# A change to a kernel

A Trainium2 kernel in Tile for eight cores. Each change is traced through the code before it is run; then its result is given, and at the end why.

## The inputs

From the reference program:

~~~python
kernel_name = 'mk_adaln_attn_ffn_d1_seqx_r8_8c3dda'
~~~

The reference program's inputs, by name, type and shape, before any split over the cores:

~~~text
x: bfloat16 [8, 256, 128]
cond_8: bfloat16 [8, 8]
L0_cond_skill_gate: bfloat16 [8, 128, 512]
L0_cond_skill_up: bfloat16 [8, 128, 512]
L0_cond_skill_down: bfloat16 [8, 512, 128]
L0_cond_shared_gate: bfloat16 [128, 512]
L0_cond_shared_up: bfloat16 [128, 512]
L0_cond_shared_down: bfloat16 [512, 128]
L0_attn_Wq: bfloat16 [128, 128]
L0_attn_bq: bfloat16 [128]
L0_attn_Wdown: bfloat16 [128, 32]
L0_attn_bdown: bfloat16 [32]
L0_attn_Wup: bfloat16 [32, 256]
L0_attn_bup: bfloat16 [256]
L0_attn_Wout: bfloat16 [128, 128]
L0_attn_bout: bfloat16 [128]
L0_cond2_W_base: bfloat16 [128, 128]
L0_cond2_b_base: bfloat16 [128]
L0_cond2_As: bfloat16 [8, 16, 128]
L0_cond2_Bs: bfloat16 [8, 128, 16]
L0_ffn_switch_w: bfloat16 [128, 8]
L0_ffn_switch_b: bfloat16 [8]
L0_ffn_w1: bfloat16 [8, 128, 512]
L0_ffn_b1: bfloat16 [8, 512]
L0_ffn_w2: bfloat16 [8, 512, 128]
L0_ffn_b2: bfloat16 [8, 128]
~~~

## The kernel

This version passes the check below.

~~~python
import concourse.bass as bass
from concourse import mybir
F32 = mybir.dt.float32
BF = mybir.dt.bfloat16
F16 = mybir.dt.float16
I32 = mybir.dt.int32
U32 = mybir.dt.uint32
ACT = mybir.ActivationFunctionType
ALU = mybir.AluOpType
AX = mybir.AxisListType
NH_POOL = 5
NEG = -1.0e30
def input_shard_spec():
    b = ("core_a", "core_b", "hbm")
    return {"x": (b, None, None), "cond_8": (b, None)}
def kernel(tc, ins, outs):
    nc = tc.nc
    out = outs[0]
    i = {k.replace("L0_", ""): v for k, v in ins.items()}
    pe, act, dve, pool, sp = nc.tensor, nc.scalar, nc.vector, nc.gpsimd, nc.sync
    with (
        tc.sbuf_pool(name="const", bufs=1) as cp,
        tc.sbuf_pool(name="work", bufs=2) as wp,
        tc.psum_pool(name="pbig", bufs=2) as pb,
        tc.psum_pool(name="pacc", bufs=1) as pa,
    ):
        def big():
            return pb.tile([128, 1024], F32, tag="big", name="big")
        def bank(tag, shape, dt=F32):
            return pa.tile(shape, dt, tag=tag, name="bank" + tag)
        def sb(shape, dt, name):
            return cp.tile(shape, dt, name=name)
        with tc.manual_schedule():
            condb = sb([128, 8], BF, "condb")
            c0row = i["cond_8"][0:1, :]
            sp.dma_start(out=condb[:], in_=c0row.partition_broadcast(128) if hasattr(c0row, "partition_broadcast") else c0row.broadcast(0, 128))
            x = sb([128, 2, 128], BF, "x")
            act.dma_start(out=x[:], in_=i["x"][0].rearrange("(p c) d -> p c d", c=2))
            wg = [sb([128, 512], BF, f"wg{j}") for j in range(3)]
            wu = [sb([128, 512], BF, f"wu{j}") for j in range(3)]
            wd = [sb([128, 4, 128], BF, f"wd{j}") for j in range(3)]
            sp.dma_start(out=wg[0][:], in_=i["cond_shared_gate"][:, :])
            act.dma_start(out=wu[0][:], in_=i["cond_shared_up"][:, :])
            sp.dma_start(out=wd[0][:], in_=i["cond_shared_down"].rearrange("(p c) d -> p c d", c=4))
            wqkv = sb([128, 384], BF, "wqkv")
            act.dma_start(out=wqkv[:, 0:128], in_=i["attn_Wq"][:, :])
            act.preload_act_table(ACT.Gelu_apprx_tanh)
            ident = sb([128, 128], BF, "ident")
            pool.memset(ident[:], 0.0)
            pool.affine_select(out=ident[:], in_=ident[:], compare_op=ALU.not_equal, fill=1.0, base=0, pattern=[[-1, 128]], channel_multiplier=1)
            wdown = sb([128, 32], BF, "wdown")
            pool.dma_start(out=wdown[:], in_=i["attn_Wdown"][:, :])
            wup = sb([32, 256], BF, "wup")
            pool.dma_start(out=wup[:], in_=i["attn_Wup"][:, :])
            bdown = sb([32, 1], BF, "bdown")
            pool.dma_start(out=bdown[:], in_=i["attn_bdown"].rearrange("(p o) -> p o", o=1))
            bup = sb([1, 256], BF, "bup")
            pool.dma_start(out=bup[:], in_=i["attn_bup"].rearrange("(o p) -> o p", o=1))
            def warm(n):
                z = big()
                for _ in range(n):
                    pe.matmul(z[:, 0:512], lhsT=zero[:, 0:128], rhs=zero[:], start=True, stop=True)
            zero = sb([128, 512], BF, "zero")
            dve.memset(zero[:].bitcast(U32), 0)
            ones = sb([1, 128], BF, "ones")
            dve.memset(ones[:], 1.0)
            sel = sb([128, 128], BF, "sel")
            dve.memset(sel[:].bitcast(U32), 0)
            dve.memset(sel[0:1, :], 1.0)
            dve.memset(sel[32:33, :], 1.0)
            bqkv = sb([128, 384], BF, "bqkv")
            dve.memset(bqkv[:].bitcast(U32), 0)
            boutp = sb([128, 128], BF, "boutp")
            dve.memset(boutp[:].bitcast(U32), 0)
            b2p = sb([128, 128], BF, "b2p")
            dve.memset(b2p[:].bitcast(U32), 0)
            bswp = sb([128, 8], BF, "bswp")
            dve.memset(bswp[:].bitcast(U32), 0)
            mpad = []
            for c in range(2):
                m = sb([128, 128], BF, f"mpad{c}")
                dve.memset(m[:].bitcast(U32), 0)
                dve.memset(m[:, 8:9], 1.0)
                mpad.append(m)
            rr_ = {}
            condf = sb([128, 8], F32, "condf")
            dve.tensor_copy(condf[:], condb[:])
            cmax = sb([128, 8], F32, "cmax")
            cidx = sb([128, 8], U32, "cidx")
            dve.max_with_indices(out_max=cmax[:], out_indices=cidx[:], in_=condf[:])
            for j in (1, 2):
                for eng, dst, src in ((sp, wg[j], "cond_skill_gate"), (act, wu[j], "cond_skill_up")):
                    r = eng.value_load(cidx[0:1, j - 1:j], min_val=0, max_val=7)
                    eng.dma_start(out=dst[:], in_=i[src][bass.ds(r, 1), :, :].rearrange("e d f -> (e d) f"))
                    rr_[eng is act, j] = r
            for j, eng in ((1, sp), (2, act)):
                eng.dma_start(out=wd[j][:], in_=i["cond_skill_down"][bass.ds(rr_[eng is act, j], 1), :, :].rearrange("e (p c) d -> (e p) c d", c=4))
            wdif = sb([128, 1], F32, "wdif")
            dve.tensor_sub(wdif[:], cmax[:, 0:1], cmax[:, 1:2])
            wth = sb([128, 1], F32, "wth")
            act.activation(wth[:], wdif[:], ACT.Tanh, scale=0.5)
            wgt = [None, sb([128, 1], F32, "w0"), sb([128, 1], F32, "w1_")]
            warm(5)
            xT_ps = bank("D", [128, 256], BF)
            for c in range(2):
                pe.transpose(xT_ps[:, c * 128:(c + 1) * 128], x[:, c, :], ident[:])
            xT = sb([128, 256], BF, "xT")
            dve.tensor_copy(xT[:], xT_ps[:])
            dve.tensor_scalar(wgt[1][:], wth[:], 0.5, 0.5, ALU.mult, ALU.add)
            dve.tensor_scalar(wgt[2][:], wth[:], -0.5, 0.5, ALU.mult, ALU.add)
            iota8 = sb([128, 8], F32, "iota8")
            pool.iota(iota8[:], pattern=[[1, 8]], base=0, channel_multiplier=0, allow_small_or_imprecise_dtypes=True)
            selm = sb([128, 8, 2], BF, "selm")
            pool.memset(selm[:], 0.0)
            pool.memset(selm[0:8], NEG)
            pool.affine_select(out=selm[0:8], in_=selm[0:8], compare_op=ALU.not_equal, fill=0.0, base=0, pattern=[[-1, 8], [0, 2]], channel_multiplier=1)
            baug = sb([128, 8, 512], BF, "baug")
            pool.tensor_copy(baug[:].bitcast(F32), selm[:].bitcast(F32).broadcast_to([128, 8, 256]))
            bs = sb([128, 8, 16], BF, "bs")
            sp.dma_start(out=bs[:], in_=i["cond2_Bs"].rearrange("e o r -> o e r"))
            wl = sb([128, 1], BF, "wl")
            sp.dma_start(out=wl[:], in_=bass.AP(c0row.tensor, 0, [[1, 8], [0, 16], [1, 1]]))
            wout = sb([128, 128], BF, "wout")
            sp.dma_start(out=wout[:], in_=i["attn_Wout"][:, :])
            as_ = sb([128, 128], BF, "as_")
            sp.dma_start(out=as_[:], in_=i["cond2_As"].rearrange("e r c -> (e r) c"))
            wbase = sb([128, 128], BF, "wbase")
            sp.dma_start(out=wbase[:], in_=i["cond2_W_base"][:, :])
            sp.dma_start(out=bqkv[0:1, 0:128], in_=i["attn_bq"].rearrange("(o p) -> o p", o=1))
            boutc = sb([128, 1], BF, "boutc")
            sp.dma_start(out=boutc[:], in_=i["attn_bout"].rearrange("(p o) -> p o", o=1))
            bbase = sb([128, 1], BF, "bbase")
            sp.dma_start(out=bbase[:], in_=i["cond2_b_base"].rearrange("(p o) -> p o", o=1))
            sww = sb([128, 8], BF, "sww")
            sp.dma_start(out=sww[:], in_=i["ffn_switch_w"][:, :])
            swb = sb([1, 8], BF, "swb")
            sp.dma_start(out=swb[:], in_=i["ffn_switch_b"].rearrange("(o p) -> o p", o=1))
            w1 = sb([128, 8, 512], BF, "w1")
            w1v = i["ffn_w1"].rearrange("e d f -> d e f")
            w2 = sb([128, 8, 4, 128], BF, "w2")
            w2v = i["ffn_w2"].rearrange("e (p c) d -> p e c d", c=4)
            sp.dma_start(out=w1[:], in_=w1v)
            sp.dma_start(out=baug[8:9], in_=i["ffn_b1"].rearrange("(o e) f -> o e f", o=1))
            sp.dma_start(out=w2[:], in_=w2v)
            sp.dma_start(out=boutp[0:1, :], in_=i["attn_bout"].rearrange("(o p) -> o p", o=1))
            sp.dma_start(out=b2p[0:8, :], in_=i["ffn_b2"][:, :])
            cT = [None, None]
            cn = [0, 0]
            parts = {}
            def up(j, c):
                cs = slice(c * 128, (c + 1) * 128)
                gu = big()
                for f in range(4):
                    pe.matmul(gu[:, f * 128:(f + 1) * 128], lhsT=wg[j][:, f::4], rhs=xT[:, cs], start=True, stop=True)
                for f in range(4):
                    pe.matmul(gu[:, 512 + f * 128:512 + (f + 1) * 128], lhsT=wu[j][:, f::4], rhs=xT[:, cs], start=True, stop=True)
                ge = wp.tile([128, 512], F32, name="ge", bufs=3)
                act.activation(ge[:], gu[:, 0:512], ACT.Gelu_apprx_tanh)
                h = wp.tile([128, 512], F32, name="h", bufs=3)
                if j == 0:
                    dve.tensor_mul(h[:], ge[:], gu[:, 512:1024])
                else:
                    dve.scalar_tensor_tensor(h[:], ge[:], wgt[j][:], gu[:, 512:1024], ALU.mult, ALU.mult)
                hh = wp.tile([128, 512], BF, name="hh", bufs=3)
                hl = wp.tile([128, 512], BF, name="hl", bufs=3)
                parts[j, c] = (h, hh, hl)
            def hi(j, c):
                act.copy(parts[j, c][1][:], parts[j, c][0][:])
            def lo(j, c, eng):
                h, hh, hl = parts[j, c]
                eng.tensor_sub(hl[:], h[:], hh[:])
            def down(j, c):
                if cT[c] is None:
                    cT[c] = bank("AB"[c], [128, 128])
                for part in parts[j, c][1:]:
                    for f in range(4):
                        pe.matmul(cT[c][:], lhsT=wd[j][:, f, :], rhs=part[:, f * 128:(f + 1) * 128], start=(cn[c] == 0), stop=(cn[c] == 23))
                        cn[c] += 1
            kview = "p (g d) -> p g d"
            vview = "p (d g) -> p g d"
            def four(t):
                return t.rearrange("p (g two d) -> p g two d", two=2, d=8)
            wdT = sb([32, 128], BF, "wdT")
            wkvlo = sb([128, 256], BF, "wkvlo")
            bkh = [sb([64, 128], BF, "bkhk"), sb([64, 128], BF, "bkhv")]
            fa = {}
            def fold_a(step):
                halves = ((0, kview), (1, vview))
                if step == 0:
                    wdT_ps = bank("C", [32, 128], BF)
                    pe.transpose(wdT_ps[:], wdown[:], ident[:])
                    act.copy(wdT[:], wdT_ps[:])
                    bkv_ps = bank("D", [64, 256])
                    pe.matmul(bkv_ps[:], lhsT=bdown[:].broadcast_to([32, 64]), rhs=wup[:], start=True, stop=False)
                    pe.matmul(bkv_ps[:], lhsT=ones[:, 0:64], rhs=bup[:], start=False, stop=True)
                    fa["bkv"] = four(bkv_ps[:])
                    fa["bkv32"] = four(bkv_ps[32:33, :])
                elif step == 1:
                    for s, rr in halves:
                        act.copy(bkh[s][:].rearrange(rr, d=8), fa["bkv"][:, :, s, :])
                elif step == 2:
                    for s, rr in halves:
                        pool.tensor_copy(bqkv[0:1, 128 + 128 * s:256 + 128 * s], bkh[s][0:1, :])
                        dve.tensor_sub(bqkv[32:33, 128 + 128 * s:256 + 128 * s].rearrange(rr, d=8), fa["bkv32"][:, :, s, :], bkh[s][32:33, :].rearrange(rr, d=8))
                elif step == 3:
                    wkv_ps = bank("C", [128, 256])
                    pe.matmul(wkv_ps[:], lhsT=wdT[:], rhs=wup[:], start=True, stop=True)
                    fa["wkv"] = four(wkv_ps[:])
                    for s, rr in halves:
                        act.copy(wqkv[:, 128 + 128 * s:256 + 128 * s].rearrange(rr, d=8), fa["wkv"][:, :, s, :])
                else:
                    for s, rr in halves:
                        dve.tensor_sub(wkvlo[:, 128 * s:128 * s + 128].rearrange(rr, d=8), fa["wkv"][:, :, s, :], wqkv[:, 128 + 128 * s:256 + 128 * s].rearrange(rr, d=8))
            def pair(ps, shape, name):
                hi_ = sb(shape, BF, name + "h")
                lo_ = sb(shape, BF, name + "l")
                act.copy(hi_[:], ps)
                dve.tensor_sub(lo_[:], ps, hi_[:])
                return hi_, lo_
            fw = {}
            wl2 = sb([128, 1], F32, "wl2")
            bbf = sb([128, 1], F32, "bbf")
            woT = sb([128, 128], BF, "woT")
            bsh = sb([128, 128], BF, "bsh")
            bsl = sb([128, 128], BF, "bsl")
            beff = sb([128, 1], F32, "beff")
            bwh = sb([64, 8], BF, "bwh")
            def fold_0():
                dve.tensor_scalar(wl2[:], wl[:], 2.0, None, ALU.mult)
                bsT_ps = bank("C", [128, 128], BF)
                pe.transpose(bsT_ps[:], bs[:].rearrange("p e r -> p (e r)"), ident[:])
                woT_ps = bank("D", [128, 128], BF)
                pe.transpose(woT_ps[:], wout[:], ident[:])
                act.activation(bsh[:], bsT_ps[:], ACT.Copy, scale=wl2[:])
                dve.scalar_tensor_tensor(bsl[:], bsT_ps[:], wl2[:], bsh[:], ALU.mult, ALU.subtract)
                dve.tensor_copy(woT[:], woT_ps[:])
            def fold_1():
                we_ps = bank("C", [128, 128])
                pe.matmul(we_ps[:], lhsT=wbase[:], rhs=ident[:], start=True, stop=False)
                pe.matmul(we_ps[:], lhsT=as_[:], rhs=bsh[:], start=False, stop=False)
                pe.matmul(we_ps[:], lhsT=as_[:], rhs=bsl[:], start=False, stop=True)
                wo_ps = bank("D", [128, 128])
                pe.matmul(wo_ps[:], lhsT=ident[:], rhs=wbase[:], start=True, stop=False)
                pe.matmul(wo_ps[:], lhsT=bsh[:], rhs=as_[:], start=False, stop=False)
                pe.matmul(wo_ps[:], lhsT=bsl[:], rhs=as_[:], start=False, stop=True)
                fw["we"] = pair(we_ps[:], [128, 128], "we")
                fw["wo"] = pair(wo_ps[:], [128, 128], "wo")
            def fold_2():
                (weh, wel), (woh, wol) = fw["we"], fw["wo"]
                m_ps = bank("C", [128, 129])
                pe.matmul(m_ps[:, 0:128], lhsT=woT[:], rhs=weh[:], start=True, stop=False)
                pe.matmul(m_ps[:, 0:128], lhsT=woT[:], rhs=wel[:], start=False, stop=True)
                pe.matmul(m_ps[:, 128:129], lhsT=weh[:], rhs=boutc[:], start=True, stop=False)
                pe.matmul(m_ps[:, 128:129], lhsT=wel[:], rhs=boutc[:], start=False, stop=True)
                ws_ps = bank("D", [128, 8])
                pe.matmul(ws_ps[:], lhsT=woh[:], rhs=sww[:], start=True, stop=False)
                pe.matmul(ws_ps[:], lhsT=wol[:], rhs=sww[:], start=False, stop=True)
                fw["ws"] = pair(ws_ps[:], [128, 8], "ws")
                fw["m"] = pair(m_ps[:, 0:128], [128, 128], "m")
                dve.tensor_copy(bbf[:], bbase[:])
                act.activation(beff[:], m_ps[:, 128:129], ACT.Identity, bias=bbf[:])
            def fold_3():
                wsh, wsl = fw["ws"]
                ms_ps = bank("C", [128, 8])
                pe.matmul(ms_ps[:], lhsT=woT[:], rhs=wsh[:], start=True, stop=False)
                pe.matmul(ms_ps[:], lhsT=woT[:], rhs=wsl[:], start=False, stop=True)
                bw_ps = bank("D", [64, 8])
                pe.matmul(bw_ps[:], lhsT=boutc[:].broadcast_to([128, 64]), rhs=wsh[:], start=True, stop=False)
                pe.matmul(bw_ps[:], lhsT=boutc[:].broadcast_to([128, 64]), rhs=wsl[:], start=False, stop=False)
                pe.matmul(bw_ps[:], lhsT=bbase[:].broadcast_to([128, 64]), rhs=sww[:], start=False, stop=False)
                pe.matmul(bw_ps[:], lhsT=ones[:, 0:64], rhs=swb[:], start=False, stop=True)
                fw["ms"] = pair(ms_ps[:], [128, 8], "ms")
                act.copy(bwh[:], bw_ps[:])
                dve.tensor_sub(bswp[32:33, :], bw_ps[32:33, :], bwh[32:33, :])
                dve.tensor_copy(bswp[0:1, :], bwh[0:1, :])
            st = {}
            def chl(c):
                chi = wp.tile([128, 128], BF, name="chi")
                clo = wp.tile([128, 128], BF, name="clo")
                act.copy(chi[:], cT[c][:])
                dve.tensor_sub(clo[:], cT[c][:], chi[:])
                st[c] = {"chi": chi, "clo": clo}
            def qkv(c):
                chi, clo = st[c]["chi"], st[c]["clo"]
                q_ps = bank("AB"[c], [128, 384])
                pe.matmul(q_ps[:], lhsT=sel[:], rhs=bqkv[:], start=True, stop=False)
                pe.matmul(q_ps[:], lhsT=chi[:], rhs=wqkv[:], start=False, stop=False)
                pe.matmul(q_ps[:, 128:384], lhsT=chi[:], rhs=wkvlo[:], start=False, stop=False)
                pe.matmul(q_ps[:], lhsT=clo[:], rhs=wqkv[:], start=False, stop=True)
                qk = wp.tile([128, 256], F32, name="qk")
                act.copy(qk[:, 128:256], q_ps[:, 128:256])
                act.copy(qk[:, 0:128], q_ps[:, 0:128])
                st[c].update(q_ps=q_ps, qk=qk)
            def vscale(c, step):
                v_ps = st[c]["q_ps"][:, 256:384]
                if step == 0:
                    vm = wp.tile([128, 1], F32, name="vm")
                    dve.tensor_reduce(vm[:], v_ps, AX.X, ALU.max, apply_absolute_value=True)
                    st[c]["vm"] = vm
                elif step == 1:
                    vm = st[c]["vm"]
                    dve.tensor_scalar(vm[:], vm[:], 1e-30, None, ALU.max)
                elif step == 2:
                    vs = wp.tile([128, 1], F32, name="vs")
                    dve.tensor_scalar(vs[:].bitcast(I32), st[c]["vm"][:].bitcast(I32), 0x7F800000, None, ALU.bitwise_and)
                    dg = wp.tile([128, 128], BF, name="dg")
                    act.activation(dg[:], ident[:], ACT.Copy, scale=vs[:])
                    st[c].update(vs=vs, dg=dg)
                else:
                    vi = wp.tile([128, 1], F32, name="vi")
                    dve.reciprocal(vi[:], st[c]["vs"][:])
                    vv = wp.tile([128, 128], F16, name="vv")
                    act.activation(vv[:], v_ps, ACT.Copy, scale=vi[:])
                    st[c]["vv"] = vv
            hv = 16 - NH_POOL
            def prods(c):
                def views(t):
                    return (t[:, 0:128].rearrange("p (h d) -> p h d", d=8).unsqueeze(2).broadcast_to([128, 16, 16, 8]),
                            t[:, 128:256].rearrange("p (g d) -> p g d", d=8).unsqueeze(1).broadcast_to([128, 16, 16, 8]))
                q4, k4 = views(st[c]["qk"])
                st[c]["ps"] = views(st[c]["q_ps"])[0], k4
                pr = wp.tile([128, 16, 16, 8], F32, name="pr")
                S = wp.tile([128, 16, 16], F32, name="S")
                st[c].update(pr=pr, S=S, q4=q4, k4=k4)
            def score_dve(c, a, b, red):
                pr, S, q4, k4 = (st[c][n] for n in ("pr", "S", "q4", "k4"))
                if red:
                    dve.tensor_reduce(S[:, a:b], pr[:, a:b], AX.X, ALU.add)
                else:
                    if a == 0:
                        q4, k4 = st[c]["ps"]
                    dve.tensor_mul(pr[:, a:b], q4[:, a:b], k4[:, a:b])
            def score_pool(c):
                pr, S, q4, k4 = (st[c][n] for n in ("pr", "S", "q4", "k4"))
                pool.tensor_mul(pr[:, hv:], q4[:, hv:], k4[:, hv:])
                pool.tensor_add(pr[:, hv:, :, 0:4], pr[:, hv:, :, 0:4], pr[:, hv:, :, 4:8])
                pool.tensor_add(pr[:, hv:, :, 0:2], pr[:, hv:, :, 0:2], pr[:, hv:, :, 2:4])
                pool.tensor_add(S[:, hv:], pr[:, hv:, :, 0], pr[:, hv:, :, 1])
            def smax(c, step):
                S = st[c]["S"]
                if step == 0:
                    mx = wp.tile([128, 16], F32, name="mx")
                    dve.tensor_reduce(mx[:], S[:], AX.X, ALU.max)
                    st[c]["mx"] = mx
                else:
                    dve.tensor_sub(S[:], S[:], st[c]["mx"][:].unsqueeze(2).broadcast_to([128, 16, 16]))
                    P = wp.tile([128, 16, 16], F32, name="P")
                    act.activation(P[:], S[:], ACT.Exp, scale=float(1.0 / 8.0 ** 0.5))
                    st[c]["P"] = P
            def weigh(c, step):
                P = st[c]["P"]
                if step == 0:
                    sm = wp.tile([128, 16], F32, name="sm")
                    dve.tensor_reduce(sm[:], P[:], AX.X, ALU.add)
                    st[c]["sm"] = sm
                elif step == 1:
                    sm = st[c]["sm"]
                    dve.reciprocal(sm[:], sm[:])
                elif step == 2:
                    Pn = wp.tile([128, 16, 16], F16, name="Pn")
                    dve.tensor_mul(Pn[:], P[:], st[c]["sm"][:].unsqueeze(2).broadcast_to([128, 16, 16]))
                    pv = wp.tile([128, 16, 8, 16], F16, name="pv")
                    st[c].update(Pn=Pn, pv=pv)
                else:
                    P4 = st[c]["Pn"][:].unsqueeze(2).broadcast_to([128, 16, 8, 16])
                    v4 = st[c]["vv"][:].rearrange("p (d g) -> p d g", d=8).unsqueeze(1).broadcast_to([128, 16, 8, 16])
                    a, b = ((0, 8), (8, 16))[step - 3]
                    dve.tensor_mul(st[c]["pv"][:, a:b], P4[:, a:b], v4[:, a:b])
            def oT(c):
                pv, dg = st[c]["pv"], st[c]["dg"]
                o_ps = bank("AB"[c], [128, 128])
                for g in range(16):
                    pe.matmul(o_ps[:], lhsT=pv[:].rearrange("p h d g -> p (h d) g")[:, :, g], rhs=dg[:], start=(g == 0), stop=(g == 15))
                ohi = wp.tile([128, 128], BF, name="ohi")
                olo = wp.tile([128, 128], BF, name="olo")
                act.copy(ohi[:], o_ps[:])
                dve.tensor_sub(olo[:], o_ps[:], ohi[:])
                st[c].update(ohi=ohi, olo=olo)
            def cond2(c):
                cs = slice(c * 128, (c + 1) * 128)
                ohi, olo = st[c]["ohi"], st[c]["olo"]
                (weh, wel), (mh, ml), (wsh, wsl), (msh, msl) = (fw[n] for n in ("we", "m", "ws", "ms"))
                lg_ps = bank("D", [128, 8])
                pe.matmul(lg_ps[:], lhsT=sel[:], rhs=bswp[:], start=True, stop=False)
                pe.matmul(lg_ps[:], lhsT=xT[:, cs], rhs=wsh[:], start=False, stop=False)
                pe.matmul(lg_ps[:], lhsT=xT[:, cs], rhs=wsl[:], start=False, stop=False)
                tT_ps = bank("C", [128, 128])
                pe.matmul(tT_ps[:], lhsT=weh[:], rhs=xT[:, cs], start=True, stop=False)
                pe.matmul(tT_ps[:], lhsT=wel[:], rhs=xT[:, cs], start=False, stop=False)
                pe.matmul(lg_ps[:], lhsT=ohi[:], rhs=msh[:], start=False, stop=False)
                pe.matmul(lg_ps[:], lhsT=ohi[:], rhs=msl[:], start=False, stop=False)
                pe.matmul(tT_ps[:], lhsT=mh[:], rhs=ohi[:], start=False, stop=False)
                pe.matmul(tT_ps[:], lhsT=ml[:], rhs=ohi[:], start=False, stop=False)
                pe.matmul(lg_ps[:], lhsT=olo[:], rhs=msh[:], start=False, stop=True)
                pe.matmul(tT_ps[:], lhsT=mh[:], rhs=olo[:], start=False, stop=True)
                tT = wp.tile([128, 128], BF, name="tT")
                act.activation(tT[:], tT_ps[:], ACT.Identity, bias=beff[:])
                st[c].update(lg_ps=lg_ps, tT=tT)
            lg = sb([128, 2, 8], F32, "lg")
            lmax = sb([128, 2, 8], F32, "lmax")
            lidx = sb([128, 2, 8], U32, "lidx")
            def route(c, step):
                if step == 0:
                    dve.tensor_copy(lg[:, c, :], st[c]["lg_ps"][:])
                elif step == 1:
                    dve.max(lmax[:, c, :], lg[:, c, :])
                elif step == 2:
                    dve.max_index(lidx[:, c, :], lmax[:, c, :], lg[:, c, :])
                elif step == 3:
                    dve.tensor_tensor(mpad[c][:, 0:8], iota8[:], lidx[:, c, 0:1].broadcast_to([128, 8]), ALU.is_equal)
                    mT_ps = bank("D", [128, 128])
                    pe.matmul(mT_ps[:], lhsT=mpad[c][:], rhs=ident[:], start=True, stop=True)
                    st[c]["mT_ps"] = mT_ps
                else:
                    mT = wp.tile([128, 128], BF, name="mT")
                    dve.tensor_copy(mT[:], st[c]["mT_ps"][:])
                    st[c]["mT"] = mT
            def resid(c):
                ohi, olo, mT = st[c]["ohi"], st[c]["olo"], st[c]["mT"]
                xy = bank("AB"[c], [128, 256])
                pe.matmul(xy[:, 128:256], lhsT=ident[:], rhs=x[:, c, :], start=True, stop=False)
                pe.matmul(xy[:, 128:256], lhsT=ohi[:], rhs=wout[:], start=False, stop=False)
                pe.matmul(xy[:, 128:256], lhsT=olo[:], rhs=wout[:], start=False, stop=False)
                pe.matmul(xy[:, 128:256], lhsT=sel[:], rhs=boutp[:], start=False, stop=True)
                pe.matmul(xy[:, 0:128], lhsT=mT[:], rhs=b2p[:], start=True, stop=False)
                st[c]["xy"] = xy
            def ffn_z(c, e2):
                tT, mT = st[c]["tT"], st[c]["mT"]
                z = big()
                for e in (2 * e2, 2 * e2 + 1):
                    for f in range(4):
                        o = (e - 2 * e2) * 512 + f * 128
                        pe.matmul(z[:, o:o + 128], lhsT=w1[:, e, f::4], rhs=tT[:], start=True, stop=False)
                        pe.matmul(z[:, o:o + 128], lhsT=baug[:, e, f::4], rhs=mT[:], start=False, stop=True)
                hf = wp.tile([128, 1024], BF, name="hf", bufs=3)
                act.activation(hf[:], z[:], ACT.Gelu_apprx_tanh)
                st[c, e2] = hf
            def ffn_y(c, e2):
                hf, xy = st[c, e2], st[c]["xy"]
                for e in (2 * e2, 2 * e2 + 1):
                    for f in range(4):
                        o = (e - 2 * e2) * 512 + f * 128
                        pe.matmul(xy[:, 0:128], lhsT=hf[:, o:o + 128], rhs=w2[:, e, f, :], start=False, stop=(e == 7 and f == 3))
            fin = sb([128, 2, 128], BF, "fin")
            ha, hb = (0, hv // 2), (hv // 2, hv)
            up(0, 0)
            up(0, 1)
            fold_a(0)
            hi(0, 0)
            fold_a(1)
            up(1, 0)
            lo(0, 0, dve)
            hi(0, 1)
            lo(0, 1, pool)
            fold_a(3)
            up(2, 0)
            down(0, 0)
            hi(1, 0)
            lo(1, 0, pool)
            fold_a(2)
            up(1, 1)
            hi(2, 0)
            fold_a(4)
            up(2, 1)
            lo(2, 0, dve)
            down(0, 1)
            down(1, 0)
            hi(1, 1)
            lo(1, 1, pool)
            fold_0()
            down(2, 0)
            chl(0)
            hi(2, 1)
            qkv(0)
            lo(2, 1, dve)
            prods(0)
            down(1, 1)
            score_pool(0)
            score_dve(0, *ha, 0)
            fold_1()
            vscale(0, 0)
            down(2, 1)
            score_dve(0, *ha, 1)
            vscale(0, 1)
            chl(1)
            fold_2()
            qkv(1)
            vscale(0, 2)
            score_dve(0, *hb, 0)
            vscale(0, 3)
            prods(1)
            score_pool(1)
            act.preload_act_table(ACT.Exp)
            score_dve(0, *hb, 1)
            fold_3()
            warm(12)
            smax(0, 0)
            vscale(1, 0)
            smax(0, 1)
            vscale(1, 1)
            score_dve(1, *ha, 0)
            vscale(1, 2)
            weigh(0, 0)
            vscale(1, 3)
            weigh(0, 1)
            score_dve(1, *ha, 1)
            weigh(0, 2)
            weigh(0, 3)
            weigh(0, 4)
            score_dve(1, *hb, 0)
            oT(0)
            cond2(0)
            score_dve(1, *hb, 1)
            route(0, 0)
            smax(1, 0)
            route(0, 1)
            smax(1, 1)
            act.preload_act_table(ACT.Gelu_apprx_tanh)
            route(0, 2)
            route(0, 3)
            weigh(1, 0)
            route(0, 4)
            for k in range(1, 5):
                weigh(1, k)
            ffn_z(0, 0)
            ffn_z(0, 1)
            resid(0)
            ffn_y(0, 0)
            oT(1)
            ffn_z(0, 2)
            cond2(1)
            for k in range(5):
                route(1, k)
            ffn_y(0, 1)
            ffn_z(0, 3)
            ffn_y(0, 2)
            ffn_z(1, 0)
            resid(1)
            ffn_y(0, 3)
            lz = sb([128, 2, 8], F32, "lz")
            dve.tensor_sub(lz[:], lg[:], lmax[:, :, 0:1].broadcast_to([128, 2, 8]))
            th = sb([128, 2, 8], F32, "th")
            act.activation(th[:], lz[:], ACT.Tanh, scale=0.5)
            den = sb([128, 2, 8], F32, "den")
            dve.tensor_scalar(den[:], th[:], -1.0, 1.0, ALU.mult, ALU.add)
            dve.reciprocal(den[:], den[:])
            dve.scalar_tensor_tensor(den[:], th[:], 1.0, den[:], ALU.add, ALU.mult)
            prob = sb([128, 2], F32, "prob")
            dve.tensor_reduce(prob[:], den[:], AX.X, ALU.add)
            dve.reciprocal(prob[:], prob[:])
            def final(c):
                xs = sb([128, 128], F32, f"xs{c}")
                act.copy(xs[:], st[c]["xy"][:, 128:256])
                dve.scalar_tensor_tensor(fin[:, c, :], st[c]["xy"][:, 0:128], prob[:, c:c + 1], xs[:], ALU.mult, ALU.add)
            ffn_z(1, 1)
            ffn_y(1, 0)
            final(0)
            ffn_z(1, 2)
            ffn_y(1, 1)
            ffn_z(1, 3)
            ffn_y(1, 2)
            ffn_y(1, 3)
            final(1)
        every = sb([128, 8, 256], BF, "every")
        with tc.collective(replica_groups=[list(range(8))], shared_outs=[every[:]], sems=1) as cc:
            (recv,) = cc.sems
            cc.remote_dma_broadcast_einops(every[:], fin[:].rearrange("p c d -> p (c d)"), remote_sem=recv, repeat="R p f -> S p R f")
            cc.wait_inc(recv, 16, acquire=[every[:]])
        nc.sync.dma_start(out=out.rearrange("b (p c) d -> p b (c d)", c=2), in_=every[:])
~~~

## The check

Each version is built for the chip and then run in the instruction-level simulator with its race detector on. The run must end, and the outputs must be finite and agree with the reference within bounds. A version can fail by a data race, a semaphore race, a deadlock, NaN or inf, wrong values, a read of memory that it has not written, or a refusal by the build. The simulator fills memory that was never written with NaN and refuses most reads of bytes that still belong to an earlier tile. Tile gives a tile its slot at its first write; tiles of one tag take their slots in the order in which the code first writes them, while other ready work may be reordered; a deadlock over slots is found when the kernel is built. The race detector takes semaphore waits and drains, with what follows from them, as order. Queue order serves between TensorE's matmuls and transposes, except in the row-tile case below; on another engine it does not order a compute instruction's write after an earlier compute instruction's read, whatever the distance. It also counts as data races, when nothing orders them, two engines on one PSUM bank and 32-partition quadrant, reads included; two matmuls from different row tiles of one tiling mode into one bank and quadrant; and two Pool instructions in which different Q7 cores both read or both write the same 16 partitions, the cores being counted from each operand's start partition. A wait on an engine's compute instruction covers its earlier compute instructions. Most reads of SBUF or PSUM bytes last written under another tensor's name are refused, padding included.

## Change 1, to the kernel above

~~~diff
--- before.py
+++ after.py
@@ -1,5 +1,6 @@
 import concourse.bass as bass
 from concourse import mybir
+from concourse.libnrt import PhysicalAddress, get_dma_mask_from_physical, logical_to_physical_core_id
 F32 = mybir.dt.float32
 BF = mybir.dt.bfloat16
 F16 = mybir.dt.float16
@@ -21,6 +22,7 @@
     with (
         tc.sbuf_pool(name="const", bufs=1) as cp,
         tc.sbuf_pool(name="work", bufs=2) as wp,
+        tc.tile_pool(name="dram", bufs=1, space=bass.MemoryType.DRAM) as dp,
         tc.psum_pool(name="pbig", bufs=2) as pb,
         tc.psum_pool(name="pacc", bufs=1) as pa,
     ):
@@ -35,7 +37,7 @@
             c0row = i["cond_8"][0:1, :]
             sp.dma_start(out=condb[:], in_=c0row.partition_broadcast(128) if hasattr(c0row, "partition_broadcast") else c0row.broadcast(0, 128))
             x = sb([128, 2, 128], BF, "x")
-            act.dma_start(out=x[:], in_=i["x"][0].rearrange("(p c) d -> p c d", c=2))
+            act.dma_start(out=x[:], in_=i["x"][0].rearrange("(c p) d -> p c d", c=2))
             wg = [sb([128, 512], BF, f"wg{j}") for j in range(3)]
             wu = [sb([128, 512], BF, f"wu{j}") for j in range(3)]
             wd = [sb([128, 4, 128], BF, f"wd{j}") for j in range(3)]
@@ -56,10 +58,10 @@
             pool.dma_start(out=bdown[:], in_=i["attn_bdown"].rearrange("(p o) -> p o", o=1))
             bup = sb([1, 256], BF, "bup")
             pool.dma_start(out=bup[:], in_=i["attn_bup"].rearrange("(o p) -> o p", o=1))
-            def warm(n):
-                z = big()
+            def warm(n, tag, after=None):
+                z = bank(tag, [128, 512])
                 for _ in range(n):
-                    pe.matmul(z[:, 0:512], lhsT=zero[:, 0:128], rhs=zero[:], start=True, stop=True)
+                    pe.matmul(z[:], lhsT=zero[:, 0:128] if after is None else after, rhs=zero[:], start=True, stop=True)
             zero = sb([128, 512], BF, "zero")
             dve.memset(zero[:].bitcast(U32), 0)
             ones = sb([1, 128], BF, "ones")
@@ -100,7 +102,7 @@
             wth = sb([128, 1], F32, "wth")
             act.activation(wth[:], wdif[:], ACT.Tanh, scale=0.5)
             wgt = [None, sb([128, 1], F32, "w0"), sb([128, 1], F32, "w1_")]
-            warm(5)
+            warm(5, "C")
             xT_ps = bank("D", [128, 256], BF)
             for c in range(2):
                 pe.transpose(xT_ps[:, c * 128:(c + 1) * 128], x[:, c, :], ident[:])
@@ -226,7 +228,6 @@
             beff = sb([128, 1], F32, "beff")
             bwh = sb([64, 8], BF, "bwh")
             def fold_0():
-                dve.tensor_scalar(wl2[:], wl[:], 2.0, None, ALU.mult)
                 bsT_ps = bank("C", [128, 128], BF)
                 pe.transpose(bsT_ps[:], bs[:].rearrange("p e r -> p (e r)"), ident[:])
                 woT_ps = bank("D", [128, 128], BF)
@@ -282,11 +283,11 @@
                 st[c] = {"chi": chi, "clo": clo}
             def qkv(c):
                 chi, clo = st[c]["chi"], st[c]["clo"]
-                q_ps = bank("AB"[c], [128, 384])
-                pe.matmul(q_ps[:], lhsT=sel[:], rhs=bqkv[:], start=True, stop=False)
-                pe.matmul(q_ps[:], lhsT=chi[:], rhs=wqkv[:], start=False, stop=False)
+                q_ps = big()[:, 0:384]
+                pe.matmul(q_ps, lhsT=sel[:], rhs=bqkv[:], start=True, stop=False)
+                pe.matmul(q_ps, lhsT=chi[:], rhs=wqkv[:], start=False, stop=False)
                 pe.matmul(q_ps[:, 128:384], lhsT=chi[:], rhs=wkvlo[:], start=False, stop=False)
-                pe.matmul(q_ps[:], lhsT=clo[:], rhs=wqkv[:], start=False, stop=True)
+                pe.matmul(q_ps, lhsT=clo[:], rhs=wqkv[:], start=False, stop=True)
                 qk = wp.tile([128, 256], F32, name="qk")
                 act.copy(qk[:, 128:256], q_ps[:, 128:256])
                 act.copy(qk[:, 0:128], q_ps[:, 0:128])
@@ -409,21 +410,25 @@
                 elif step == 3:
                     dve.tensor_tensor(mpad[c][:, 0:8], iota8[:], lidx[:, c, 0:1].broadcast_to([128, 8]), ALU.is_equal)
                     mT_ps = bank("D", [128, 128])
-                    pe.matmul(mT_ps[:], lhsT=mpad[c][:], rhs=ident[:], start=True, stop=True)
                     st[c]["mT_ps"] = mT_ps
+                elif step == 4:
+                    pe.matmul(st[c]["mT_ps"][:], lhsT=mpad[c][:], rhs=ident[:], start=True, stop=True)
                 else:
                     mT = wp.tile([128, 128], BF, name="mT")
                     dve.tensor_copy(mT[:], st[c]["mT_ps"][:])
                     st[c]["mT"] = mT
             def resid(c):
-                ohi, olo, mT = st[c]["ohi"], st[c]["olo"], st[c]["mT"]
-                xy = bank("AB"[c], [128, 256])
-                pe.matmul(xy[:, 128:256], lhsT=ident[:], rhs=x[:, c, :], start=True, stop=False)
-                pe.matmul(xy[:, 128:256], lhsT=ohi[:], rhs=wout[:], start=False, stop=False)
-                pe.matmul(xy[:, 128:256], lhsT=olo[:], rhs=wout[:], start=False, stop=False)
-                pe.matmul(xy[:, 128:256], lhsT=sel[:], rhs=boutp[:], start=False, stop=True)
-                pe.matmul(xy[:, 0:128], lhsT=mT[:], rhs=b2p[:], start=True, stop=False)
-                st[c]["xy"] = xy
+                ohi, olo = st[c]["ohi"], st[c]["olo"]
+                xb = bank("C", [128, 128])
+                pe.matmul(xb[:], lhsT=ident[:], rhs=x[:, c, :], start=True, stop=False)
+                pe.matmul(xb[:], lhsT=sel[:], rhs=boutp[:], start=False, stop=False)
+                pe.matmul(xb[:], lhsT=ohi[:], rhs=wout[:], start=False, stop=False)
+                pe.matmul(xb[:], lhsT=olo[:], rhs=wout[:], start=False, stop=True)
+                xs = sb([128, 128], F32, f"xs{c}")
+                dve.tensor_copy(xs[:], xb[:])
+                y = bank("AB"[c], [128, 128])
+                pe.matmul(y[:], lhsT=st[c]["mT"][:], rhs=b2p[:], start=True, stop=False)
+                st[c].update(xs=xs, y=y)
             def ffn_z(c, e2):
                 tT, mT = st[c]["tT"], st[c]["mT"]
                 z = big()
@@ -436,44 +441,45 @@
                 act.activation(hf[:], z[:], ACT.Gelu_apprx_tanh)
                 st[c, e2] = hf
             def ffn_y(c, e2):
-                hf, xy = st[c, e2], st[c]["xy"]
+                hf, y = st[c, e2], st[c]["y"]
                 for e in (2 * e2, 2 * e2 + 1):
                     for f in range(4):
                         o = (e - 2 * e2) * 512 + f * 128
-                        pe.matmul(xy[:, 0:128], lhsT=hf[:, o:o + 128], rhs=w2[:, e, f, :], start=False, stop=(e == 7 and f == 3))
-            fin = sb([128, 2, 128], BF, "fin")
+                        pe.matmul(y[:], lhsT=hf[:, o:o + 128], rhs=w2[:, e, f, :], start=False, stop=(e == 7 and f == 3))
+            fin = [sb([128, 128], BF, "fin0"), sb([128, 128], BF, "fin1")]
             ha, hb = (0, hv // 2), (hv // 2, hv)
             up(0, 0)
             up(0, 1)
             fold_a(0)
             hi(0, 0)
             fold_a(1)
+            lo(0, 0, dve)
             up(1, 0)
-            lo(0, 0, dve)
             hi(0, 1)
             lo(0, 1, pool)
             fold_a(3)
             up(2, 0)
-            down(0, 0)
             hi(1, 0)
             lo(1, 0, pool)
-            fold_a(2)
+            down(0, 0)
             up(1, 1)
             hi(2, 0)
+            lo(2, 0, dve)
+            up(2, 1)
+            fold_a(2)
             fold_a(4)
-            up(2, 1)
-            lo(2, 0, dve)
-            down(0, 1)
             down(1, 0)
             hi(1, 1)
             lo(1, 1, pool)
-            fold_0()
             down(2, 0)
             chl(0)
             hi(2, 1)
             qkv(0)
+            dve.tensor_scalar(wl2[:], wl[:], 2.0, None, ALU.mult)
+            fold_0()
             lo(2, 1, dve)
             prods(0)
+            down(0, 1)
             down(1, 1)
             score_pool(0)
             score_dve(0, *ha, 0)
@@ -493,13 +499,14 @@
             act.preload_act_table(ACT.Exp)
             score_dve(0, *hb, 1)
             fold_3()
-            warm(12)
+            warm(6, "A")
             smax(0, 0)
             vscale(1, 0)
             smax(0, 1)
             vscale(1, 1)
             score_dve(1, *ha, 0)
             vscale(1, 2)
+            warm(6, "A", st[1]["dg"][:])
             weigh(0, 0)
             vscale(1, 3)
             weigh(0, 1)
@@ -508,30 +515,37 @@
             weigh(0, 3)
             weigh(0, 4)
             score_dve(1, *hb, 0)
+            score_dve(1, *hb, 1)
             oT(0)
             cond2(0)
-            score_dve(1, *hb, 1)
-            route(0, 0)
             smax(1, 0)
-            route(0, 1)
             smax(1, 1)
             act.preload_act_table(ACT.Gelu_apprx_tanh)
+            route(0, 0)
+            route(0, 1)
+            weigh(1, 0)
             route(0, 2)
+            weigh(1, 1)
             route(0, 3)
-            weigh(1, 0)
             route(0, 4)
-            for k in range(1, 5):
-                weigh(1, k)
+            weigh(1, 2)
+            route(0, 5)
+            weigh(1, 3)
+            weigh(1, 4)
             ffn_z(0, 0)
             ffn_z(0, 1)
+            oT(1)
             resid(0)
             ffn_y(0, 0)
-            oT(1)
+            cond2(1)
             ffn_z(0, 2)
-            cond2(1)
-            for k in range(5):
-                route(1, k)
             ffn_y(0, 1)
+            route(1, 0)
+            route(1, 1)
+            route(1, 2)
+            route(1, 3)
+            route(1, 4)
+            route(1, 5)
             ffn_z(0, 3)
             ffn_y(0, 2)
             ffn_z(1, 0)
@@ -549,9 +563,7 @@
             dve.tensor_reduce(prob[:], den[:], AX.X, ALU.add)
             dve.reciprocal(prob[:], prob[:])
             def final(c):
-                xs = sb([128, 128], F32, f"xs{c}")
-                act.copy(xs[:], st[c]["xy"][:, 128:256])
-                dve.scalar_tensor_tensor(fin[:, c, :], st[c]["xy"][:, 0:128], prob[:, c:c + 1], xs[:], ALU.mult, ALU.add)
+                dve.scalar_tensor_tensor(fin[c][:], st[c]["y"][:], prob[:, c:c + 1], st[c]["xs"][:], ALU.mult, ALU.add)
             ffn_z(1, 1)
             ffn_y(1, 0)
             final(0)
@@ -561,9 +573,19 @@
             ffn_y(1, 2)
             ffn_y(1, 3)
             final(1)
-        every = sb([128, 8, 256], BF, "every")
-        with tc.collective(replica_groups=[list(range(8))], shared_outs=[every[:]], sems=1) as cc:
-            (recv,) = cc.sems
-            cc.remote_dma_broadcast_einops(every[:], fin[:].rearrange("p c d -> p (c d)"), remote_sem=recv, repeat="R p f -> S p R f")
-            cc.wait_inc(recv, 16, acquire=[every[:]])
-        nc.sync.dma_start(out=out.rearrange("b (p c) d -> p b (c d)", c=2), in_=every[:])
+        land = dp.tile([2, 8, 128, 128], BF, name="land", addr_space="Local")
+        with tc.collective(replica_groups=[list(range(8))], shared_outs=[land[:]], sems=2) as cc:
+            for arm in tc.SwitchCoreId([mybir.EngineType.Pool], n=256):
+                rank = arm.logical % 8
+                here = int(arm) % 128
+                def phys(r):
+                    return logical_to_physical_core_id(arm.logical - rank + r, arm.node_id_4)
+                root = PhysicalAddress.from_phys(phys(0), node_id=arm.node_id_4)
+                for c in range(2):
+                    cc.remote_dma(land[c, rank], fin[c][:], remote_sem=cc.sems[c], pid=root.pnc, routing_id=root.rid, dma_engine_mask=get_dma_mask_from_physical(here, phys(0)))
+                if rank == 0:
+                    total = sum(bin(get_dma_mask_from_physical(phys(r), phys(0))).count("1") for r in range(8))
+                    for c in range(2):
+                        cc.wait_inc(cc.sems[c], total, acquire=[land[c]])
+        for c in range(2):
+            nc.sync.dma_start(out=out.rearrange("b (c p) d -> c b p d", c=2)[c], in_=land[c])
~~~

### Trace

**Step 1. The diff, hunk by hunk.**
- The import adds three address helpers. A DRAM pool `dp` is opened.
- `x` is loaded as `"(c p) d -> p c d"`, so its token index becomes c*128+p.
- `warm` takes a tag and an optional stationary operand. It uses one bank of tag C or A instead of a `big` tile.
- `wl2` is computed outside `fold_0`.
- `q_ps` moves from tags A/B to the first 384 columns of a `big` tile.
- `route` gets six steps, with the transpose matmul alone in step 4.
- `resid` uses bank C for the residual, copies it to `xs`, and uses A/B for `y` alone.
- `fin` becomes two tiles, and the schedule is reordered.
- `every` and the broadcast become a DRAM tile `land` [2,8,128,128], written by remote DMAs to one root with two semaphores.

**Step 2. Layout of tokens.** The load puts token c*128+p in `x[p, c, :]`. Scores are formed per partition between the 16 head groups of one token, so tokens do not mix and the order is free. `fin[c]` holds [p, d]. The output view `"b (c p) d -> c b p d"` indexed by c has shape [8,128,128], and `land[c]` has shape [8,128,128]. For c=1, p=3 the row is 131 on both sides. Load and store agree.

**Step 3. PSUM total.** `big` is 4 KiB, so two slots take four banks. Tags A, B, C and D take one each, and `[128, 512]` F32 is exactly 2 KiB. The total is eight banks.

**Step 4. Does `q_ps` in `big` stall on slots?** Six `up` calls come first, the last being `up(2, 1)`. `qkv(0)` and `qkv(1)` then take the two slots as their gate and up readers finish. No `big()` follows until `ffn_z(0, 0)`. The late readers of `q_ps(1)` are `score_dve(1, *ha, 0)` and `vscale(1, 3)`, both above it in the code. The output columns 0:384 lie in one bank, and the opening matmul with `start=True` covers all 384 columns before the 128:384 one accumulates. No wait points backwards here.

**Step 5. `warm` on C and A.** `warm(5, "C")` precedes `wdT_ps`. `warm(6, "A")` follows `chl(0)`, the last reader of `cT[0]`, and the second A tile follows the first on the same engine. `st[1]["dg"]` is BF [128,128], written in `vscale(1, 2)` just above. `oT(0)` takes A next. These products are never read.

**Step 6. The `hh` and `hl` slots, three each.** First writes of `hh` go (0,0), (0,1), (1,0), (2,0), (1,1), (2,1). `hi(2, 0)` needs one slot back, and `down(0, 0)` stands above it. At `hi(1, 1)` the tiles (0,1), (1,0) and (2,0) hold the three slots, and `down(0, 1)` now stands far below, after `qkv(0)`.

Could this close a cycle? If the slot had to be that of (0,1), ACT would wait for `down(0, 1)`, which is behind `qkv(0)` on TensorE. `qkv(0)` in turn waits for `chl(0)`, which is behind `hi(1, 1)` on ACT. But `down(1, 0)` is directly above `hi(1, 1)` and is the last reader of (1,0). A pool that hands out any freed slot gives that one. `hi(2, 1)` likewise gets the slot of (2,0) after `down(2, 0)`. `hl` repeats this with `lo(1, 1, pool)` and `lo(2, 1, dve)`. Slots come from a free pool, so the cycle does not close; strict rotation would close it.

**Step 7. `h` and `ge`.** `h(1,1)` needs an earlier `h` gone, and `lo(0, 0, dve)` and `lo(0, 1, pool)` precede it. `h(2,1)` has `lo(1, 0, pool)` above it. Readers come before the new writes.

**Step 8. Folds.** `fold_a(2)` reads D and fills `bqkv` before `qkv(0)`. `fold_a(4)` reads C and fills `wkvlo`, also before. `fold_0` then takes C and D, with `wl2` written on the line above it. `cT[1]` still receives 24 matmuls from `down(0,1)`, `down(1,1)` and `down(2,1)` before `chl(1)`, so both the first-start and last-stop counts hold.

**Step 9. Route and resid.** `lg_ps(0)` in D is copied by `route(0, 0)` before step 4 first writes `mT_ps`. Step 5 reads that before `cond2(1)` takes D. For chunk 1 all six steps are called. Bank C runs `tT_ps(0)`, `xb(0)`, `tT_ps(1)`, `xb(1)`, each read before the next is written. `y(0)` takes A after `ohi` and `olo` were read, and `y(1)` takes B likewise. `xb` and `y` are in different banks, so neither `start` clears the other's bits. `final` reads one PSUM tensor, `y`, plus SBUF `xs`, within the limit of one PSUM tensor input that the Trainium skill's PSUM page gives for VectorE.

**Step 10. `hf`, three slots.** `ffn_z(0, 3)` follows `ffn_y(0, 0)`, `ffn_z(1, 0)` follows `ffn_y(0, 1)`, and `ffn_z(1, 1)` follows `ffn_y(0, 2)`. A slot is free each time.

**Step 11. Remote semaphores.** Each rank sends `fin[c]` to `land[c, rank]` on the root, on the engines of its mask, raising `cc.sems[c]`. The wait is the sum of mask bit counts over r = 0..7. The Trainium skill's DMA page says each participating engine posts +1 and only the full count means landed. The old 16 for eight senders fits two engines each. Each c has its own semaphore, and the wait is for all senders' increments, so no part of c=1 can satisfy c=0. Slices for ranks 0, 3 and 7 are disjoint. `acquire=[land[c]]` links the wait to the later store.

**Step 12. Who writes `land` on ranks 1 to 7?** Every sender addresses `root`, and only `if rank == 0` waits. The closing store is unconditional, so a non-root rank copies its own `land`, which no remote write reached. If the check examines those copies or refuses that DRAM read, the version fails. The printed lines do not say which cores' outputs are compared. Sending to one root only makes sense where the root's output is the one that counts, and no compute instruction touches those bytes.

**Step 13. Weighing.** On the root, every line traced closes. Two risks remain: the unwritten `land` on the other ranks, as an unwritten read or NaN, and the `hh` slot order as a deadlock. The riskiest new access is the store from `land[c]`, closed on the root by `cc.wait_inc(cc.sems[c], total, acquire=[land[c]])`. The forecast is a narrow pass.

Verdict before the run: it passes the check (chance of passing: 58 in 100).

### Result

The version produced NaN or inf.

~~~text
concourse.bass_interp.WorkerFailure: Worker process crashed during simulation: 5 (exit code 1), 7 (exit code 1)
Worker 5 raised bass_rust.NonfiniteError: land_952 has 131072 nan elements, 100%
(The other workers' errors are in this exception's `raised`, and on stderr.)
~~~

## Trying a fix

Step 12 found this fault. Workers 5 and 7 crashed; worker 5 found `land_952` entirely NaN. The 131072 elements are one half, 8*128*128, which the unconditional store reads. Every rank needs all eight blocks, as the broadcast into `every` supplied, so `root` becomes each peer in turn.

~~~diff
--- before.py
+++ after.py
@@ -581,11 +581,11 @@
                 def phys(r):
                     return logical_to_physical_core_id(arm.logical - rank + r, arm.node_id_4)
-                root = PhysicalAddress.from_phys(phys(0), node_id=arm.node_id_4)
                 for c in range(2):
-                    cc.remote_dma(land[c, rank], fin[c][:], remote_sem=cc.sems[c], pid=root.pnc, routing_id=root.rid, dma_engine_mask=get_dma_mask_from_physical(here, phys(0)))
-                if rank == 0:
-                    total = sum(bin(get_dma_mask_from_physical(phys(r), phys(0))).count("1") for r in range(8))
-                    for c in range(2):
-                        cc.wait_inc(cc.sems[c], total, acquire=[land[c]])
+                    for r in range(8):
+                        peer = PhysicalAddress.from_phys(phys(r), node_id=arm.node_id_4)
+                        cc.remote_dma(land[c, rank], fin[c][:], remote_sem=cc.sems[c], pid=peer.pnc, routing_id=peer.rid, dma_engine_mask=get_dma_mask_from_physical(here, phys(r)))
+                total = sum(bin(get_dma_mask_from_physical(phys(r), phys(rank))).count("1") for r in range(8))
+                for c in range(2):
+                    cc.wait_inc(cc.sems[c], total, acquire=[land[c]])
         for c in range(2):
             nc.sync.dma_start(out=out.rearrange("b (c p) d -> c b p d", c=2)[c], in_=land[c])
~~~

Each receiver gets eight disjoint blocks per half, and its own `total` sums the masks of exactly those eight sends, so both stores read complete data. Sends per core rise from 2 to 16, inside each of 256 arms. The risks are the Pool queue's capacity, a mask count that differs from the increments posted, and a fault in the reordered schedule that the NaN stop hid. The store reached on worker 5 makes a build deadlock unlikely. Chance of passing: 66 in 100.

The patched version passed the check.

The run confirms that filling every rank's `land` ends the NaN; it was not run on a chip. "Every rank needs all eight blocks" is proven only for the store, which reads them on every rank, not for the outputs. The patch cures the fault but gives up the one-root gather: 16 sends per core instead of 2. Moving the store into the `rank == 0` arm would end the read on the other ranks and keep the one-root gather, but would leave their `out` unwritten.

## Why change 1 failed

The rule is that each core has its own `land`, and a read of it needs a write into that same copy. This follows from the check's fill of never-written memory with NaN. `cc.wait_inc` supplies no bytes: it makes later accesses to the `acquire=` buffer, here the store from `land[c]`, wait for the count.

Before the change, the broadcast filled `every` on all eight cores, and each core waited for it.

On a chip (not run) the non-root ranks would copy whatever their DRAM held into their outputs, while the root's store still follows its wait.

The trace in hindsight. Step 12 reached the exact place: "The closing store is unconditional, so a non-root rank copies its own `land`, which no remote write reached." It then let the point turn on which outputs are compared. That was the wrong question: the stated check fails a version for NaN or for reading memory it has not written, whichever output is compared later. The read happens on ranks 1 to 7 on every schedule.

Step 13 then weighed a certain fault as a risk and closed it "on the root" only.

The other doubt, the `hh` slot order in step 6, did not stop the build: this version reached simulation, and the patched version keeps the same schedule.

To carry over. When an all-core broadcast becomes a send to one root, list for each rank who writes the landing buffer, and check that every read of it runs only on a rank whose own copy has been written, by a peer or by itself; an unfilled read by a DMA such as this store fails this check even if its output is unused.
